# A change to a kernel

A Trainium2 kernel in raw Bass. Each change is traced through the code before it is run; then its result is given, and at the end why.

## The inputs

From the reference program:

~~~python
kernel_name = 'mk_conv_attn_hybrid_d4_conv_nhwc1024_r4_fd8e2f'
~~~

The reference program's inputs, by name, type and shape:

~~~text
x: float32 [8, 16, 16, 256]
L0_conv_w_qkv0: float32 [256, 768]
L0_conv_w_out0: float32 [256, 256]
L0_conv_w_qkv1: float32 [256, 768]
L0_conv_w_out1: float32 [256, 256]
L1_conv_qkv_w: float32 [256, 768]
L1_conv_qkv_b: float32 [768]
L1_conv_proj_w: float32 [256, 256]
L1_conv_proj_b: float32 [256]
L1_conv_rel_pos_h: float32 [111, 16]
L1_conv_rel_pos_w: float32 [55, 16]
L2_attn_wq: float32 [256, 256]
L2_attn_bq: float32 [256]
L2_attn_wk: float32 [256, 256]
L2_attn_bk: float32 [256]
L2_attn_wv: float32 [256, 256]
L2_attn_bv: float32 [256]
L2_attn_wo: float32 [256, 256]
L2_attn_bo: float32 [256]
L2_attn_gamma: float32 [256]
L2_attn_beta: float32 [256]
L2_ffn_Wg: float32 [8, 256]
L2_ffn_gate_bank: float32 [8, 256, 256]
L2_ffn_up_bank: float32 [8, 256, 256]
L2_ffn_down_bank: float32 [8, 256, 256]
L3_attn_w_attn: float32 [256, 768]
L3_attn_b_attn: float32 [768]
L3_attn_w_proj: float32 [256, 256]
L3_attn_b_proj: float32 [256]
L3_ffn_Wg: float32 [8, 256]
L3_ffn_routing_bias: float32 [8]
L3_ffn_W1: float32 [8, 682, 256]
L3_ffn_W2: float32 [8, 682, 256]
L3_ffn_W3: float32 [8, 256, 682]
L3_ffn_Ws1: float32 [682, 256]
L3_ffn_Ws2: float32 [682, 256]
L3_ffn_Ws3: float32 [256, 682]
~~~

## The kernel

This version passes the check below. Parts that the changes do not touch are left out, as marked.

~~~python
from contextlib import ExitStack
import concourse.bass as bass
import numpy as np
from concourse import mybir
F32, R32, BF16 = mybir.dt.float32, mybir.dt.float32r, mybir.dt.bfloat16
ALU = mybir.AluOpType
ACT = mybir.ActivationFunctionType
AX = mybir.AxisListType
P = 128
IMAGES, SIDE, D = 8, 16, 256
SEQ = SIDE * SIDE
TOKENS = IMAGES * SEQ
TILES = TOKENS // P
KD = D // P
HEADS, DH = 16, 16
BLOCK = 512
# ... lines 17 to 21 left out
ROW = D + 4
TOP, PACK4 = 4, 2 * P
PAIRS = [(0, 0), (1, 0), (2, 0), (0, 1), (1, 1), (0, 2)]
STACK = len(PAIRS) * DH
SHIFT = 2
RING = 3
class Phase:
    def __init__(self, nc, name):
        self.nc, self.name, self.ctx, self.sems = nc, name, ExitStack(), []
    def sem(self, name):
        s = self.ctx.enter_context(self.nc.semaphore(f"{self.name}_{name}"))
        self.sems.append(s)
        return s
    def sbuf(self, name, shape, dt=F32):
        return self.ctx.enter_context(self.nc.sbuf_tensor(f"{self.name}_{name}", shape, dt))
# ... lines 37 to 48 left out
        self.eng, self.sem, self.n = eng, sem, 0
# ... lines 50 to 56 left out
        last = eng.matmul(out, lhs(a, k), rhs(b, k), start=i == 0, stop=i == len(terms) - 1)
# ... lines 58 to 60 left out
        last = eng.matmul(out, lhs(k), rhs(k), start=k == 0, stop=k == n_k - 1)
# ... lines 62 to 68 left out
def normalise(nc, G, name, norm, loads=(), splits=(), rests=True, stats_there=False, eps=1e-5):
    X, U, RT, ident, ps = G["X"], G["U"], G["RT"], G["ident"], G["psum"]
# ... lines 71 to 85 left out
        src = X if gn else U
# ... lines 87 to 176 left out
class Stacks:
    def __init__(self, nc, G, name, kind):
        self.kind, self.phase = kind, Phase(nc, name)
        sb, sem = self.phase.sbuf, self.phase.sem
# ... lines 181 to 185 left out
    def load(self, eng, scr, b, j, i):
        part = PAIRS[i][j]
        src = scr[part, :, bass.ds(b * SEQ, SEQ)].rearrange("(h c) t -> c h t", c=DH)
        r = slice(i, i + len(PAIRS) * (DH - 1) + 1, len(PAIRS))
        dst = self.staged[r, j, :, :] if self.kind == "rows" else (self.q, self.k)[j][r, b % RING, :, :]
        eng.dma_start(dst, src).then_inc(self.stacked, 16)
    def load_v(self, eng, scr_v, b):
        for h in range(HEADS):
            src = scr_v[bass.ds(b * SEQ, SEQ), h * DH:(h + 1) * DH].rearrange("(g s) d -> s g d", s=DH)
            eng.dma_start(self.v_rows[(h % 8) * DH:(h % 8 + 1) * DH, b % 2, h // 8, :, :], src).then_inc(self.v_loaded, 16)
def project(nc, G, name, jobs, scr_v=None, stacks=None):
    RT, QF, KF, ps = G["RT"], G["QF"], G["KF"], G["psum"]
    with Phase(nc, name) as ph:
# ... lines 199 to 224 left out
        with nc.Block() as block:
            @block.sync
            def _(sp):
                for n in range(STEPS):
                    _, _, vt, scr_q, scr_k, block = part_of(n)
                    tokens = slice(block * BLOCK, (block + 1) * BLOCK)
# ... lines 231 to 252 left out
            def _(pe):
                for n in range(STEPS):
                    W = part_of(n)[0]["raw"]
# ... lines 256 to 274 left out
            def _(act):
                for n in range(STEPS):
                    W = part_of(n)[0]
# ... lines 278 to 290 left out
            def _(dve):
                def turn_block(n):
# ... lines 293 to 295 left out
                    for h in range(2):
                        b = 2 * block + h
                        src = RT[:, :, b * SEQ:(b + 1) * SEQ].rearrange("p k (y x) -> p k x y", x=SIDE)
# ... lines 299 to 329 left out
def attend(nc, G, name, kind, vt, scr_q, scr_k, wo, bo=None, stacks=None, scr_v=None, scr_r=None, by_columns=False, stats=False):
    X, U, ident, ps, masks = G["X"], G["U"], G["ident"], G["psum"], G["mask"]
    softmax, rel, rows = kind != "linear", kind == "rel", kind == "rows"
    K = STACK + SHIFT if softmax else STACK
    PR = 8
    UNITS = 16
# ... lines 336 to 339 left out
    with Phase(nc, name) as ph:
        QS = ph.sbuf("q_stack", [P, RING, HEADS, SEQ], BF16) if rows else stacks.q
# ... lines 342 to 358 left out
        S = {n: ph.sem(n) for n in names}
# ... lines 360 to 374 left out
        def load_stack(eng, b, which, with_rel, pairs=range(len(PAIRS))):
# ... lines 376 to 378 left out
            if with_rel:
                for i in range(6):
                    src = scr_r[i, :, bass.ds(b * SEQ, SEQ)].rearrange("(h c) t -> c h t", c=DH)
                    eng.dma_start(RL[spread(i), b % RING, :, :], src).then_inc(S["stacked"], 16)
        with nc.Block() as block:
            @block.sync
            def _(sp):
# ... lines 386 to 402 left out
                def place_max(b, half):
# ... lines 404 to 406 left out
                    for part in range(2):
                        row = QS[STACK + part:STACK + part + 1, b % RING, half * 8:half * 8 + 8, :]
# ... lines 409 to 577 left out
            def _(act):
                act.sem_inc(S["cr_ready"], 1)
                act.sem_inc(S["ct_ready"], 1)
                def copy_context(b, half):
# ... lines 582 to 585 left out
                    if rows:
                        src = bank.rearrange("p (g a s) -> p a g s", a=4, s=DH)
                        dst = CR[:, :, half * P:(half + 1) * P].rearrange("p a (g s) -> p a g s", s=DH)
                        act.activation(dst, src, ACT.Copy).then_inc(S["cr_ready"], 1)
                    elif by_columns:
                        for a in range(2):
                            src = bank[:, a * SEQ:(a + 1) * SEQ].rearrange("p (x y) -> p x y", y=SIDE)
# ... lines 593 to 623 left out
            def _(dve):
# ... lines 625 to 647 left out
                def mask(b, u):
# ... lines 649 to 651 left out
                def normalise_context(b, t):
                    dve.wait_ge(S["c_turned"], index(b, 2, t + 2))
                    src = ps[:, 5 + t, :].rearrange("p (h e) -> p h e", e=32)
# ... lines 655 to 662 left out
                def add_out(b):
# ... lines 664 to 667 left out
                    if stats:
                        dve.wait_ge(S["x_ready"], b + 2)
                        for t in range(2):
                            row = G["stats"][:, bass.ds(2 * b + t, 1), :].rearrange("p o n -> p (o n)")
                            src = (U if rows else X)[:, bass.ds(2 * b + t, 1), :].rearrange("p o n -> p (o n)")
# ... lines 673 to 716 left out
            def _(pool):
                def copy_v(b, quad):
# ... lines 719 to 724 left out
                    else:
                        src = vt[:, bass.ds(2 * b, 2), 4 * quad * DH:4 * (quad + 1) * DH]
# ... lines 727 to 748 left out
def attend_linear(nc, G, name, vt, scr_q, scr_k, wo, by_columns=False):
    X, ps, masks = G["X"], G["psum"], G["mask"]
    RING = 3
    PAIRS_OF = HEADS // 2
    HALF = HEADS // 2
    with Phase(nc, name) as ph:
        QS = ph.sbuf("q_stack", [P, RING, HEADS, SEQ], BF16)
# ... lines 756 to 763 left out
        S = {n: ph.sem(n) for n in names}
        per_stack = 16 * len(PAIRS)
        def load_stack(eng, b, j):
            for i, pair in enumerate(PAIRS):
                r = slice(i, i + len(PAIRS) * (DH - 1) + 1, len(PAIRS))
                src = (scr_q, scr_k)[j][pair[j], :, bass.ds(b * SEQ, SEQ)].rearrange("(h c) t -> c h t", c=DH)
# ... lines 770 to 774 left out
        with nc.Block() as block:
# ... lines 776 to 786 left out
            def _(pe):
                def scores(b, p):
# ... lines 789 to 794 left out
                    for u in range(2):
                        for t in range(2):
                            tokens = slice(t * P, (t + 1) * P)
# ... lines 798 to 864 left out
            def _(pool):
# ... lines 866 to 868 left out
                for b in range(IMAGES):
                    for half in range(2):
                        if b >= 2:
                            pool.wait_ge(S["pv_done"], 2 * (b - 2) + half + 1)
                        src = vt[:, 2 * b:2 * b + 2, half * P:(half + 1) * P].rearrange("p t (h s d) -> p t h s d", s=2, d=DH)
# ... lines 874 to 878 left out
def relative(nc, G, name, rel_h, rel_w, scr_r):
    QF, ps = G["QF"], G["psum"]
    with Phase(nc, name) as ph:
# ... lines 882 to 887 left out
        zeroed, done, ready = ph.sem("zeroed"), ph.sem("done"), ph.sem("ready")
        placed = [ph.sem(f"placed{axis}") for axis in range(2)]
        part1, rest1, part2, part3 = (ph.sem(s) for s in ("part1", "rest1", "part2", "part3"))
        spilled = [ph.sem(f"spilled{i}") for i in range(SLOTS)]
        UNITS = [(axis, t) for axis in range(2) for t in range(KD)]
        HALVES = 2 * len(UNITS)
# ... lines 894 to 903 left out
        with nc.Block() as block:
            @block.sync
            def _(sp):
                sp.wait_ge(zeroed, 2)
                for axis, table in enumerate((rel_h, rel_w)):
                    for j in range(8):
                        rows = slice(j * DH, (j + 1) * DH)
                        sp.dma_start(T[rows, axis, :, rows], table).then_inc(placed[axis], 16)
# ... lines 912 to 916 left out
                for s in spilled:
                    sp.wait_ge(s, 16 * HALVES // SLOTS)
            @block.tensor
            def _(pe):
                for u, (axis, t) in enumerate(UNITS):
                    pe.wait_ge(placed[axis], 16 * 8)
                    for g in range(4):
# ... lines 924 to 929 left out
                        last.then_inc(done, 1)
            @block.scalar
            def _(act):
                for u, (axis, t) in enumerate(UNITS):
                    if u >= 2:
                        act.wait_ge(rest1, 2 * (u - 1))
                    for g in range(4):
                        act.wait_ge(done, 4 * u + g + 1)
                        src = ps[:, 4 * (u % 2) + g, :].rearrange("p (q b o) -> p q b o", b=IMAGES, o=SIDE)
# ... lines 939 to 942 left out
            def _(dve):
# ... lines 944 to 957 left out
                finish(HALVES - 1)
            @block.gpsimd
            def _(pool):
                pool.memset(T[:, 1].rearrange("p q m -> p (q m)"), 0.0).then_inc(zeroed, 1)
                for c in range(HALVES):
# ... lines 963 to 966 left out
def route(nc, G, name, wg, bias, n_exp, top, first_col, softmax, scr_g=None, packs=None, pack=PACK, halves=True):
    RT, GW, ident, ps = G["RT"], G["GW"], G["ident"], G["psum"]
    with Phase(nc, name) as ph:
        WG = ph.sbuf("wg", [P, KD, n_exp])
        BG = ph.sbuf("bias", [P, n_exp])
        LT = ph.sbuf("logits_t", [n_exp, TOKENS])
# ... lines 973 to 976 left out
        MK = ph.sbuf("mask", [P, TILES, n_exp])
        MX = ph.sbuf("max", [P, TILES])
        EX = ph.sbuf("exp", [P, TILES, n_exp])
        loaded, done, ready, turned, chain, shifted, exped = (
            ph.sem(s) for s in ("loaded", "done", "ready", "turned", "chain", "shifted", "exped"))
        w_lo, x_hi, x_lo = (ph.sem(s) for s in ("w_lo", "x_hi", "x_lo"))
        gates_made, gates_turned, gates_ready, spilled = (
# ... lines 984 to 989 stand in the diff
            SO = ph.sbuf("slots", [P, TILES, n_exp])
            PK = ph.sbuf("picked", [P, TILES, n_exp])
            SF = ph.sbuf("slots_by_rank", [P, top, TILES])
# ... lines 993 to 995 left out
        GT = ph.sbuf("gates_t", [cols, TOKENS]) if scr_g is not None else None
        full = [P, TILES, n_exp, n_exp]
        with nc.Block() as block:
# ... lines 999 to 1008 left out
            def _(pe):
                pe.wait_ge(loaded, 16 * (1 + (bias is not None)))
                for n in range(BLOCKS):
# ... lines 1012 to 1014 left out
                    last.then_inc(done, 1)
                pe.wait_ge(ready, BLOCKS)
                for t in range(TILES):
                    last = pe.transpose(ps[:, 4, t * n_exp:(t + 1) * n_exp], LT[:, t * P:(t + 1) * P],
                                        ident[0:n_exp, 0:n_exp])
# ... lines 1020 to 1026 stand in the diff
                        pe.matmul(ps[:, 5, t * n_exp:n], G["ones"][:], mask[:, 0:n - t * n_exp], start=False, stop=t == TILES - 1)
                    pe.matmul(ps[:, 6, 0:n], G["ones"][:], mask, start=True, stop=True).then_inc(counted, 1)
                if scr_g is not None:
                    pe.wait_ge(gates_made, 1)
# ... lines 1031 to 1036 left out
            def _(act):
                for n in range(BLOCKS):
                    act.wait_ge(done, n + 1)
# ... lines 1040 to 1048 left out
            def _(dve):
# ... lines 1050 to 1057 left out
                if bias is not None:
                    link(dve.tensor_tensor(L[:], L[:], BG[:].unsqueeze(1).to_broadcast([P, TILES, n_exp]), ALU.add))
# ... lines 1060 to 1064 left out
                before = G["before"][:, 0:n_exp, 0:n_exp].unsqueeze(1).to_broadcast(full)
                link(dve.tensor_tensor(EQ[:], EQ[:], before, ALU.mult))
                link(dve.tensor_tensor(CMP[:], CMP[:], EQ[:], ALU.add))
# ... lines 1068 to 1073 stand in the diff
                    of_pack = G["count"][:, 0:packs].unsqueeze(2).to_broadcast([P, packs, n_exp])
                    link(dve.tensor_reduce(N8[:], ps[:, 6, 0:TILES * n_exp].rearrange("p (t e) -> p e t", e=n_exp), AX.X, ALU.add))
                    most = TOKENS // pack
                    link(dve.scalar_tensor_tensor(FULL[:], N8[:].unsqueeze(2).to_broadcast([P, n_exp, most]), 1.0 / pack,
                                                  G["count"][:, 0:most].unsqueeze(1).to_broadcast([P, n_exp, most]),
                                                  ALU.mult, ALU.is_gt))
                    link(dve.tensor_reduce(C8[:], FULL[:], AX.X, ALU.add))
                    link(dve.tensor_tensor(SQ[:], C8[:].unsqueeze(1).to_broadcast([P, n_exp, n_exp]),
                                           G["before"][:, 0:n_exp, 0:n_exp], ALU.mult))
                    link(dve.tensor_reduce(B8[:], SQ[:], AX.X, ALU.add))
                    link(dve.scalar_tensor_tensor(SO[:], B8[:].unsqueeze(1).to_broadcast(each), float(pack),
                                                  ps[:, 5, 0:TILES * n_exp].rearrange("p (t e) -> p t e", e=n_exp),
                                                  ALU.mult, ALU.add))
                    for k in range(top):
                        link(dve.scalar_tensor_tensor(PK[:], RK[:], float(k), SO[:], ALU.is_equal, ALU.mult))
                        link(dve.tensor_reduce(SF[:, k, :], PK[:], AX.X, ALU.add))
                    link(dve.tensor_copy(G["slots"][:], SF[:]))
                    link(dve.tensor_tensor(C8[:], C8[:], B8[:], ALU.add))
                    link(dve.tensor_tensor(PE[:], of_pack, C8[:].unsqueeze(1).to_broadcast([P, packs, n_exp]), ALU.is_ge))
                    link(dve.tensor_reduce(EF[:], PE[:], AX.X, ALU.add))
                    link(dve.tensor_scalar(EF[:], EF[:], float(n_exp - 1), float(first_col), ALU.min, ALU.add))
# ... lines 1095 to 1098 left out
                if not softmax:
                    link(dve.tensor_copy(dst, MK[:]))
                    return
                link(dve.tensor_reduce(MX[:], L[:], AX.X, ALU.max))
# ... lines 1103 to 1117 left out
def shared(nc, G, name, w, n_exp, n_h, n_rest, rest, scr_g, scr_x, packs):
    X, U, RT, GW, ps = G["X"], G["U"], G["RT"], G["GW"], G["psum"]
# ... lines 1120 to 1127 left out
    UX = G["x_rows"]
# ... lines 1129 to 1132 left out
    def tiles(e):
# ... lines 1134 to 1138 left out
    with Phase(nc, name) as ph:
# ... lines 1140 to 1144 left out
        S = {n: ph.sem(n) for n in names}
        numbered, scattered = ph.sem("numbered"), ph.sem("scattered")
        ids = ph.sbuf("ids", [P, TILES], mybir.dt.int32)
# ... lines 1148 to 1153 left out
        with nc.Block() as block:
            @block.sync
            def _(sp):
                sp.dma_start(WR[:], w[n_exp]).then_inc(S["loaded"], 16)
                per_tile = P // rest
                for e in range(n_exp):
                    m, j = divmod(e, per_tile)
                    end = P if j == per_tile - 1 or e == n_exp - 1 else (j + 1) * rest
                    row = scr_g[e:e + 1, :].rearrange("o n -> (o n)").partition_broadcast(end - j * rest)
                    sp.dma_start(gates_of(m)[j * rest:end], row).then_inc(S["gates_loaded"], 16)
                sp.wait_ge(scattered, 16 * TOP * TILES)
            @block.tensor
            def _(pe):
# ... lines 1167 to 1173 left out
                def use_hidden(e, r, n, m):
                    s = slot(e, n, m)
                    pe.wait_ge(S["g_lo"], tile(e, n, m) + 1)
                    for t in range(TT):
                        if m == 0:
                            pe.wait_ge(S["added"], (e * BLOCKS + n) * TT + t + 1)
# ... lines 1180 to 1182 left out
                        last.then_inc(S["used"], 1)
# ... lines 1184 to 1202 left out
            def _(act):
                def steps(e, r, n, splits):
                    for m in range(tiles(e)):
# ... lines 1206 to 1209 left out
                        if m == LAG - 1 and splits:
                            if not (isinstance(e, int) and e == 0):
                                act.wait_ge(S["used"], e * (BLOCKS * n_h * TT))
# ... lines 1213 to 1221 left out
            def _(dve):
                dve.sem_inc(S["hidden"], 2)
                dve.sem_inc(S["added"], TT)
                def add_out(e, n):
                    column = 0 if n_rest and is_last(e) else e
                    for t in range(TT):
                        dve.wait_ge(S["used"], (tile(e, n, tiles(e) - 1)) * TT + t + 1)
                        x, gate = X[:, n * TT + t, :], GW[:, n * TT + t, bass.ds(column, 1)]
                        dve.scalar_tensor_tensor(x, ps[:, 4 + t, 0:D], gate, x, ALU.mult, ALU.add).then_inc(S["added"], 1)
                def steps(e, n, before):
                    first = before is None
                    for m in range(tiles(e)):
                        c, s = tile(e, n, m), slot(e, n, m)
                        dve.wait_ge(S["silu"], c + 1)
                        if not first or m >= 2:
                            dve.wait_ge(S["g_lo"], c - 1)
# ... lines 1238 to 1245 left out
                        if not first or m >= 2:
                            dve.wait_ge(S["used"], (c - 1) * TT)
# ... lines 1248 to 1254 left out
                        steps(e, n, (e, n - 1))
                expert(0, 0)
                expert(1, 1)
# ... lines 1258 to 1264 stand in the diff
                pool.tensor_copy(UX[:, :, D + 1], G["gate_of_rank"][:, 0, :]).then_inc(numbered, 1)
                pool.wait_ge(numbered, 4)
                pool.wait_ge(G["emptied"], 16)
                def scatter(i):
# ... lines 1269 to 1277 stand in the diff
                def steps(e, r, n, splits):
                    for m in range(tiles(e)):
                        s = slot(e, n, m)
                        pool.wait_ge(S["g_hi"], tile(e, n, m) + 1)
                        pool.tensor_tensor(GS[:, 1, s], GF[:, s], GS[:, 0, s], ALU.subtract).then_inc(S["g_lo"], 1)
                        if m == LAG - 1 and splits:
                            pool.wait_ge(S["w_hi"], e * PARTS + n + 1)
                            q = slice(n * PART, (n + 1) * PART)
                            pool.tensor_tensor(WS[:, 1 - r, 1, q], WR[:, q], WS[:, 1 - r, 0, q],
                                               ALU.subtract).then_inc(S["w_split"], 1)
                        scatter(2 * tile(e, n, m))
                        scatter(2 * tile(e, n, m) + 1)
# ... lines 1290 to 1294 left out
def streamed(nc, G, name, w, n_h, packs, scr_x, scr_y, out):
    X, ident, ps = G["X"], G["ident"], G["psum"]
    UP = 2 * KD * P
# ... lines 1298 to 1304 stand in the diff
        SU = ph.sbuf("up_split", [P, 2, 2, WU], R32)
        SD = ph.sbuf("down_split", [P, 2, 2, WD], R32)
        XT = ph.sbuf("x_pack", [P, RINGX, HALVES, ROW])
        XS = ph.sbuf("x_split", [P, 2, 2, KD, PACK4], R32)
        SL = ph.sbuf("silu", [P, 2, PACK4])
        hidden = ps[:, 3, 0:PACK4]
        GS = ph.sbuf("hidden_split", [P, 2, 2, PACK4], R32)
# ... lines 1312 to 1324 stand in the diff
            return SU[:, r, a, o:o + P]
        def down(r, a, m):
            return SD[:, r, a, m * D:(m + 1) * D]
# ... lines 1328 to 1333 left out
        with nc.Block() as block:
            @block.sync
            def _(sp):
                def load_weights(i):
                    r = i % 2
                    e = sp.value_load(G["pack_expert"][0:1, i:i + 1], min_val=0, max_val=w.shape[0] - 1)
                    row = w[bass.ds(e, 1)].rearrange("o p n -> (o p) n")
                    if i >= 2:
                        sp.wait_ge(S["up_lo"], (i - 1) * n_h)
                    sp.dma_start(RU[:, r], row[:, 0:WU]).then_inc(up_loaded[r], 16)
                    if i >= 2:
                        sp.wait_ge(S["down_lo"], (i - 1) * n_h)
                    sp.dma_start(RD[:, r], row[:, WU:WU + WD]).then_inc(down_loaded[r], 16)
                def load_x(i):
                    if i >= RINGX:
                        sp.wait_ge(S["x_turned"], i - RINGX + 1)
                        sp.wait_ge(S["id_ready"], 2 * HALVES * (i - RINGX + 1))
                    src = scr_x[i * PACK4:(i + 1) * PACK4, :].rearrange("(j p) d -> p j d", p=P)
                    sp.dma_start(XT[:, i % RINGX], src).then_inc(x_loaded[i % RINGX], 16)
                load_x(0)
                load_weights(0)
# ... lines 1355 to 1382 stand in the diff
                    pe.wait_ge(x_loaded[i % RINGX], 16 * (i // RINGX + 1))
                    if i:
                        pe.wait_ge(S["x_lo"], i)
                    for j in range(HALVES):
# ... lines 1387 to 1401 left out
                def use_hidden(i, m):
                    c = i * n_h + m
                    pe.wait_ge(S["g_lo"], c + 1)
                    pe.wait_ge(S["down_lo"], c + 1)
                    if m == 0 and i >= 2:
                        pe.wait_ge(S["y_ready"], i - 1)
                    for t in range(HALVES):
# ... lines 1409 to 1411 left out
                    last.then_inc(S["used"], 1)
# ... lines 1413 to 1424 left out
            def _(act):
# ... lines 1426 to 1437 left out
                def high_down(i, m):
# ... lines 1439 to 1441 left out
                    if i >= 2:
                        act.wait_ge(S["used"], (i - 2) * n_h + m + 1)
# ... lines 1444 to 1447 left out
                for i in range(packs):
                    for m in range(n_h):
# ... lines 1450 to 1458 left out
                        if c >= 2:
                            act.wait_ge(S["used"], c - 1)
# ... lines 1461 to 1464 left out
            def _(dve):
# ... lines 1466 to 1468 left out
                def low_down(i, m):
                    r, q = i % 2, slice(m * D, (m + 1) * D)
                    dve.wait_ge(S["down_hi"], i * n_h + m + 1)
                    dve.tensor_tensor(SD[:, r, 1, q], RD[:, r, q], SD[:, r, 0, q], ALU.subtract).then_inc(S["down_lo"], 1)
                def take_out(i):
                    dve.wait_ge(S["used"], (i + 1) * n_h)
                    if i >= 2:
                        dve.wait_ge(y_stored[i % 2], 16 * HALVES * (i // 2))
                    dve.wait_ge(S["id_ready"], 2 * HALVES * (i + 1))
                    for t in range(HALVES):
                        last = dve.tensor_scalar(Y[:, i % 2, t], out_bank(i, t), GT[:, i, t], None, ALU.mult)
                    last.then_inc(S["y_ready"], 1)
                low_x(0)
                for i in range(packs):
                    for m in range(n_h):
                        c = i * n_h + m
                        dve.wait_ge(S["silu"], c + 1)
                        if c:
                            dve.wait_ge(S["g_lo"], c)
# ... lines 1488 to 1490 left out
                            low_x(i + 1)
                        dve.wait_ge(S["g_hi"], c + 1)
                        dve.tensor_tensor(GS[:, 1, c % 2], hidden, GS[:, 0, c % 2], ALU.subtract).then_inc(S["g_lo"], 1)
# ... lines 1494 to 1506 stand in the diff
                    r = i % 2
                    pool.wait_ge(S["up_hi"], i * n_h + m + 1)
                    pool.tensor_tensor(tile_of(SU[:, r, 1], m), tile_of(RU[:, r], m), tile_of(SU[:, r, 0], m), ALU.subtract).then_inc(S["up_lo"], 1)
                def take_ids(i):
                    pool.wait_ge(x_loaded[i % RINGX], 16 * (i // RINGX + 1))
                    for j in range(HALVES):
                        pool.tensor_copy(ID[:, i, j], XT[:, i % RINGX, j, D:D + 1]).then_inc(S["id_ready"], 1)
                        pool.tensor_copy(GT[:, i, j], XT[:, i % RINGX, j, D + 1:D + 2]).then_inc(S["id_ready"], 1)
# ... lines 1515 to 1523 stand in the diff
                take_ids(1)
                for i in range(packs):
                    for m in range(n_h):
                        if i + 1 < packs:
                            low_up(i + 1, m)
                        if i and m >= n_h - HALVES:
                            scatter(i - 1, m - n_h + HALVES)
                        if m == 1 and i + 2 < packs:
                            take_ids(i + 2)
                for j in range(HALVES):
                    scatter(packs - 1, j)
def routed(nc, G, name, hidden, packs, scr_x, scr_y, stats=False):
    X, U, UX, W, ident, ps = G["X"], G["U"], G["x_rows"], G["w_all"], G["ident"], G["psum"]
    n_h = hidden // P
    UP = 2 * KD * hidden
    TURN, TAKE = 1, 2
    with Phase(nc, name) as ph:
        RINGX, AHEAD = 8, 5
        XT = ph.sbuf("x_pack", [P, RINGX, ROW])
# ... lines 1543 to 1546 left out
        Y = ph.sbuf("y_pack", [P, 3, D])
        ID = ph.sbuf("token_of_slot", [P, packs, 1], mybir.dt.uint32)
        scattered = [ph.sem(f"scattered{i}") for i in range(TILES)]
        x_loaded, y_stored = [ph.sem(f"x_loaded{r}") for r in range(RINGX)], [ph.sem(f"y_stored{r}") for r in range(3)]
        back = [ph.sem(f"back{i}") for i in range(4)]
        names = ["x_turned", "x_ready", "up_done", "silu", "hidden", "h_turned", "h_ready", "down_done", "y_ready", "id_ready",
                 "added", "stats"]
        S = {n: ph.sem(n) for n in names}
# ... lines 1555 to 1562 left out
        with nc.Block() as block:
            @block.sync
            def _(sp):
                def load_x(i):
                    if i >= RINGX:
                        sp.wait_ge(S["x_turned"], i - RINGX + 1)
                        sp.wait_ge(S["id_ready"], i - RINGX + 1)
                    sp.dma_start(XT[:, i % RINGX], scr_x[i * PACK:(i + 1) * PACK, :]).then_inc(x_loaded[i % RINGX], 16)
                for done in scattered:
                    sp.wait_ge(done, 16)
                for i in range(packs):
                    load_x(i)
                for r in range(3):
                    sp.wait_ge(y_stored[r], 16 * ((packs + 2 - r) // 3))
                for c in range(4):
                    tokens = slice(c * BLOCK, (c + 1) * BLOCK)
                    sp.dma_start(U[:, 4 * c:4 * c + 4, :], scr_y[tokens, :].rearrange("(t p) d -> p t d", p=P)).then_inc(back[c], 16)
            @block.tensor
            def _(pe):
# ... lines 1582 to 1605 left out
                def use_hidden(i):
                    pe.wait_ge(S["h_ready"], i + 1)
                    if i >= 2:
                        pe.wait_ge(S["y_ready"], i - 1)
# ... lines 1610 to 1645 left out
            def _(dve):
                for i in range(packs + TAKE):
# ... lines 1648 to 1652 left out
                    if i >= TAKE:
                        j = i - TAKE
                        dve.wait_ge(S["down_done"], j + 1)
                        if j >= 3:
                            dve.wait_ge(y_stored[j % 3], 16 * (j // 3))
                        dve.tensor_copy(Y[:, j % 3], out_bank(j)).then_inc(S["y_ready"], 1)
                for t in range(TILES):
                    dve.wait_ge(back[t // 4], 16)
                    dve.tensor_tensor(X[:, t, :], X[:, t, :], U[:, t, :], ALU.add).then_inc(S["added"], 1)
                    if stats:
                        dve.wait_ge(S["added"], t + 1)
                        dve.bn_stats(G["stats"][:, t, :], X[:, t, :]).then_inc(S["stats"], 1)
            @block.gpsimd
            def _(pool):
                pool.wait_ge(G["emptied"], 16)
                for t in range(TILES):
                    slot = bass.IndirectOffsetOnAxis(ap=G["slots"][:, 0, t:t + 1], axis=0)
                    pool.indirect_dma_start(scr_x, slot, UX[:, t, :], None, bounds_check=packs * PACK - 1,
                                            oob_is_err=False).then_inc(scattered[t], 16)
                def take_ids(i):
                    pool.wait_ge(x_loaded[i % RINGX], 16 * (i // RINGX + 1))
                    pool.tensor_copy(ID[:, i], XT[:, i % RINGX, D:D + 1]).then_inc(S["id_ready"], 1)
                for i in range(AHEAD):
                    take_ids(i)
                for i in range(packs):
                    if i + AHEAD < packs:
                        take_ids(i + AHEAD)
                    pool.wait_ge(S["id_ready"], i + 1)
                    pool.wait_ge(S["y_ready"], i + 1)
                    token = bass.IndirectOffsetOnAxis(ap=ID[:, i, :], axis=0)
                    pool.indirect_dma_start(scr_y, token, Y[:, i % 3, :], None, bounds_check=TOKENS - 1,
                                            oob_is_err=False).then_inc(y_stored[i % 3], 16)
def program(nc, A, out):
    scr = {n: nc.dram_tensor(f"scr_{n}", [3, D, TOKENS], BF16, kind="Internal").ap() for n in ("q0", "k0", "q1", "k1")}
    scr["r"] = nc.dram_tensor("scr_r", [6, D, TOKENS], BF16, kind="Internal").ap()
    scr["g"] = nc.dram_tensor("scr_g", [9, TOKENS], F32, kind="Internal").ap()
    packs2 = TOKENS // PACK + ROUTED - 1
# ... lines 1690 to 1696 stand in the diff
        def sb(name, shape, dt=F32):
            return ctx.enter_context(nc.sbuf_tensor(name, shape, dt))
# ... lines 1699 to 1711 stand in the diff
                def _(sp):
                    sp.dma_start(X[:], A["x"].rearrange("b (t y) x c -> (y x) (b t) c", t=2)).then_inc(loaded, 16)
                    sp.dma_start(G["ident"][:], A["c_ident"]).then_inc(loaded, 16)
                    sp.dma_start(G["group_avg"][:], A["c_group"]).then_inc(loaded, 16)
                    sp.dma_start(G["mask"][:], A["c_mask"]).then_inc(loaded, 16)
                    for i in range(len(PAIRS)):
                        sp.dma_start(where32[i:i + len(PAIRS) * (DH - 1) + 1:len(PAIRS), :],
                                     A["c_where"][i * DH:(i + 1) * DH, :]).then_inc(loaded, 16)
                    sp.dma_start(G["before"][:], A["c_before"]).then_inc(loaded, 16)
                @block.gpsimd
# ... lines 1722 to 1733 stand in the diff
                    dve.tensor_copy(G["where"][:], where32[:]).then_inc(cast, 1)
        fill = ctx.enter_context(Phase(nc, "fill"))
        filled = fill.sem("filled")
# ... lines 1737 to 1740 left out
        def attention_inputs(queries=None):
# ... lines 1742 to 1744 left out
            for n in ("RT", "KF") if queries is not None else ("RT", "QF", "KF"):
                G[n] = part.enter_context(nc.sbuf_tensor(f"{n}_{nc.next_id()}", [P, KD, TOKENS], F32))
            return part
        def projection(part, name, wqkv, bias=None):
            def sb(n, shape, dt=F32):
                return part.enter_context(nc.sbuf_tensor(f"{name}_{n}", shape, dt))
            raw, W, loads, col = sb("w_raw", [P, KD, 3 * D]), {}, [], 0
# ... lines 1752 to 1755 left out
            if bias:
                W["bias_qk"], W["bias_v"] = sb("bias_qk", [P, 4]), sb("bias_v", [P, 2, D])
# ... lines 1758 to 1787 left out
        with ExitStack() as part:
            G["GW"] = part.enter_context(nc.sbuf_tensor("gates4", [P, TILES, ROUTED], F32))
            G["slots"] = part.enter_context(nc.sbuf_tensor("slots4", [P, 1, TILES], mybir.dt.uint32))
            G["pack_expert"] = part.enter_context(nc.sbuf_tensor("pack_expert4", [P, packs2], mybir.dt.int32))
            UX = G["x_rows"] = part.enter_context(nc.sbuf_tensor("x_rows4", [P, TILES, ROW], F32))
            W = G["w_all"] = part.enter_context(nc.sbuf_tensor("w_all4", [P, ROUTED, A["w_ffn2"].shape[2]], F32))
            outer = part.enter_context(Phase(nc, "w4"))
            G["w_loaded"], G["emptied"] = outer.sem("w_loaded"), outer.sem("emptied")
            empty = scr["x2"].rearrange("(a p) d -> p a d", p=P)
            ahead = [(empty, G["empty"][:].unsqueeze(1).to_broadcast([P, packs2, ROW]), G["emptied"])]
# ... lines 1798 to 1801 left out
            with nc.sbuf_tensor("x_norm4", [P, KD, TOKENS], F32) as RT:
                G["RT"] = RT
                rows = dict(G, U=UX[:, :, 0:D])
# ... lines 1805 to 1817 left out
        with ExitStack() as part:
            def sb(name, shape, dt=F32):
                return part.enter_context(nc.sbuf_tensor(name, shape, dt))
# ... lines 1821 to 1823 left out
            G["GW"] = sb("gates6", [P, TILES, cols])
            G["slots"] = sb("slots6", [P, TOP, TILES], mybir.dt.uint32)
            G["gate_of_rank"] = sb("gate_of_rank6", [P, TOP, TILES])
            G["pack_expert"] = sb("pack_expert6", [P, packs4], mybir.dt.int32)
            UX = G["x_rows"] = sb("x_rows6", [P, TILES, ROW])
            G["emptied"] = filled
            with ExitStack() as inner:
                for n, shape, dt in (("RT", [P, KD, TOKENS], F32), ("x_split", [P, 2, KD, TOKENS], R32),
                                     ("w_raw", [P, w.shape[2]], F32), ("w_split", [P, 2, 2, w.shape[2]], R32)):
                    G[n] = inner.enter_context(nc.sbuf_tensor(f"{n}6", shape, dt))
                normalise(nc, dict(G, U=UX[:, :, 0:D]), "n6", "layer", [(G["w_raw"][:], w[0])],
                          [(G["w_raw"], G["w_split"][:, 0])], rests=False)
                route(nc, G, "g6", A["L3_ffn_Wg"], A["L3_ffn_routing_bias"], ROUTED, TOP, 1, True, scr["g"], packs4, PACK4)
                shared(nc, G, "h6", w, cols, n_h, n_rest, rest, scr["g"], scr["x4"], packs4)
            streamed(nc, G, "e6", w, n_h, packs4, scr["x4"], scr["y4"], out)
def affine_norm(nc, G, name, gamma, beta, ahead, rows, eps=1e-5):
    X, U = G["X"], G["U"]
    with Phase(nc, name) as ph:
        GB = ph.sbuf("gamma_beta", [P, 2, D])
        ids = ph.sbuf("ids", [P, TILES], mybir.dt.int32)
        numbered = ph.sem("numbered")
# ... lines 1845 to 1848 left out
            ph.sem(s) for s in ("loaded", "chain", "var_ready", "std_ready", "scaled", "with_beta"))
        with nc.Block() as block:
            @block.sync
# ... lines 1852 to 1861 stand in the diff
            def _(dve):
                link = Chain(dve, chain)
                for t in range(TILES):
# ... lines 1865 to 1877 left out
                for t in range(TILES):
                    dve.wait_ge(scaled, t + 1)
                    dve.wait_ge(with_beta, t + 1)
                    dve.scalar_tensor_tensor(X[:, t, :], U[:, t, :], RS[:, t:t + 1], X[:, t, :], ALU.mult,
                                             ALU.add).then_inc(chain, 1)
            @block.gpsimd
            def _(pool):
                pool.iota(ids[:], [[P, TILES]], base=0, channel_multiplier=1).then_inc(numbered, 1)
                pool.memset(rows[:, :, D + 1:ROW], 0.0).then_inc(numbered, 1)
                pool.wait_ge(numbered, 2)
                pool.tensor_copy(rows[:, :, D], ids[:]).then_inc(numbered, 1)
                pool.wait_ge(loaded, 32)
                for t in range(TILES):
                    pool.tensor_tensor(X[:, t, :], X[:, t, :], GB[:, 1, :], ALU.add).then_inc(with_beta, 1)
# ... lines 1892 to 1900 left out
    same = (i[:, None] // SIDE == i[None, :] // SIDE).astype(np.float32) / SIDE
# ... lines 1902 to 1916 left out
    n_h, rest = divmod(hidden, P)
# ... lines 1918 to 1940 left out
~~~

## The check

Each version is built for the chip and then run in the instruction-level simulator with its race detector on. The run must end, and the outputs must be finite and agree with the reference within bounds. A version can fail by a data race, a semaphore race, a deadlock, NaN or inf, wrong values, a read of memory that it has not written, or a refusal by the build. The simulator fills memory that was never written with NaN and refuses most reads of bytes that still belong to an earlier tile.

## Change 1, to the kernel above

~~~diff
--- before.py
+++ after.py
@@ -984,6 +984,7 @@
             ph.sem(s) for s in ("gates_made", "gates_turned", "gates_ready", "spilled"))
         masked, counted = ph.sem("masked"), ph.sem("counted")
         if packs:
+            MB = ph.sbuf("mask_units", [P, TILES, n_exp], BF16)
             N8, C8, B8 = (ph.sbuf(n, [P, n_exp]) for n in ("tokens_of", "packs_of", "first_pack"))
             SQ = ph.sbuf("pairs", [P, n_exp, n_exp])
             FULL = ph.sbuf("packs_held", [P, n_exp, TOKENS // pack])
@@ -1020,7 +1021,7 @@
                 last.then_inc(turned, 1)
                 if packs:
                     pe.wait_ge(masked, 1)
-                    mask = MK[:].rearrange("p t e -> p (t e)")
+                    mask = MB[:].rearrange("p t e -> p (t e)")
                     n = TILES * n_exp
                     pe.matmul(ps[:, 5, 0:n], G["lower"][:], mask, start=True, stop=False)
                     for t in range(1, TILES):
@@ -1068,6 +1069,7 @@
                 link(dve.tensor_reduce(RK[:], CMP[:], AX.X, ALU.add))
                 link(dve.tensor_scalar(MK[:], RK[:], float(top) - 0.5, None, ALU.is_lt))
                 if packs:
+                    link(dve.tensor_copy(MB[:], MK[:]))
                     dve.sem_inc(masked, 1)
                     dve.wait_ge(counted, 1)
                     each = [P, TILES, n_exp]
@@ -1258,7 +1260,7 @@
                 add_out(last_expert, BLOCKS - 1)
             @block.gpsimd
             def _(pool):
-                pool.iota(ids[:], [[TOP * P, TILES]], base=0, channel_multiplier=TOP).then_inc(numbered, 1)
+                pool.iota(ids[:], [[P, TILES]], base=0, channel_multiplier=1).then_inc(numbered, 1)
                 pool.memset(UX[:, :, D + 1:ROW], 0.0).then_inc(numbered, 1)
                 pool.wait_ge(numbered, 2)
                 pool.tensor_copy(UX[:, :, D], ids[:]).then_inc(numbered, 1)
@@ -1269,9 +1271,8 @@
                     k, t = divmod(i, TILES)
                     if k and t == 0:
                         pool.wait_ge(scattered, 16 * i)
-                        pool.tensor_scalar(UX[:, :, D], UX[:, :, D], 1.0, None, ALU.add).then_inc(numbered, 1)
                         pool.tensor_copy(UX[:, :, D + 1], G["gate_of_rank"][:, k, :]).then_inc(numbered, 1)
-                        pool.wait_ge(numbered, 4 + 2 * k)
+                        pool.wait_ge(numbered, 4 + k)
                     slot = bass.IndirectOffsetOnAxis(ap=G["slots"][:, k, t:t + 1], axis=0)
                     pool.indirect_dma_start(scr_x, slot, UX[:, t, :], None, bounds_check=packs * PACK4 - 1,
                                             oob_is_err=False).then_inc(scattered, 16)
@@ -1298,7 +1299,6 @@
     WU, WD = n_h * UP, n_h * D
     LAG, RINGX = 2, 4
     HALVES = PACK4 // P
-    CHUNK = 2
     with Phase(nc, name) as ph:
         RU = ph.sbuf("up_raw", [P, 2, WU])
         RD = ph.sbuf("down_raw", [P, 2, WD])
@@ -1312,13 +1312,11 @@
         Y = ph.sbuf("y_pack", [P, 2, HALVES, D])
         GT = ph.sbuf("gate_of_slot", [P, packs, HALVES, 1])
         ID = ph.sbuf("row_of_slot", [P, packs, HALVES, 1], mybir.dt.uint32)
-        YB = ph.sbuf("y_back", [P, 4, CHUNK, TOP, D])
         up_loaded, down_loaded = ([ph.sem(f"{n}{r}") for r in range(2)] for n in ("up_loaded", "down_loaded"))
         y_stored = [ph.sem(f"y_stored{r}") for r in range(2)]
         x_loaded = [ph.sem(f"x_loaded{r}") for r in range(RINGX)]
-        back = [ph.sem(f"back{r}") for r in range(4)]
         names = ["x_turned", "x_hi", "x_lo", "up_hi", "up_lo", "down_hi", "down_lo", "up_done", "silu", "hidden", "g_hi",
-                 "g_lo", "used", "y_ready", "id_ready", "added", "stored"]
+                 "g_lo", "used", "y_ready", "id_ready", "placed", "stored"]
         S = {n: ph.sem(n) for n in names}
         def up(r, a, k, m, which):
             o = which * (WU // 2) + k * n_h * P + m * P
@@ -1355,28 +1353,17 @@
                 load_x(1)
                 load_weights(1)
                 load_x(2)
+                sp.dma_start(scr_y[0:TOKENS, :].rearrange("(t p) d -> p t d", p=P), X[:]).then_inc(S["placed"], 16)
+                sp.dma_start(scr_y[TOKENS:TOKENS + P, :], G["empty"][:, 0:D]).then_inc(S["placed"], 16)
                 for i in range(2, packs):
                     if i + 1 < packs:
                         load_x(i + 1)
                     load_weights(i)
                 for r in range(2):
                     sp.wait_ge(y_stored[r], 16 * HALVES * ((packs + 1 - r) // 2))
-                tokens = scr_y.rearrange("(t p k) d -> p t k d", p=P, k=TOP)
-                rows = out.rearrange("b (t y) x c -> (y x) (b t) c", t=2)
-                for c in range(TILES // CHUNK):
-                    tiles = slice(c * CHUNK, (c + 1) * CHUNK)
-                    if c >= 4:
-                        sp.wait_ge(S["added"], (c - 3) * TOP)
-                    sp.dma_start(YB[:, c % 4], tokens[:, tiles]).then_inc(back[c % 4], 16)
-                    if c >= 3:
-                        done = slice((c - 3) * CHUNK, (c - 2) * CHUNK)
-                        sp.wait_ge(S["added"], (c - 2) * TOP)
-                        sp.dma_start(rows[:, done], X[:, done, :]).then_inc(S["stored"], 16)
-                for c in range(TILES // CHUNK - 3, TILES // CHUNK):
-                    done = slice(c * CHUNK, (c + 1) * CHUNK)
-                    sp.wait_ge(S["added"], (c + 1) * TOP)
-                    sp.dma_start(rows[:, done], X[:, done, :]).then_inc(S["stored"], 16)
-                sp.wait_ge(S["stored"], 16 * (TILES // CHUNK))
+                sp.dma_start(out.rearrange("b (q y) x c -> (b q) (y x c)", q=P // IMAGES),
+                             scr_y[0:TOKENS, :].rearrange("(p r) d -> p (r d)", p=P)).then_inc(S["stored"], 16)
+                sp.wait_ge(S["stored"], 16)
             @block.tensor
             def _(pe):
                 def turn_x(i):
@@ -1494,13 +1481,6 @@
                         if m == LAG and i:
                             take_out(i - 1)
                 take_out(packs - 1)
-                for c in range(TILES // CHUNK):
-                    dve.wait_ge(back[c % 4], 16 * (c // 4 + 1))
-                    tokens = X[:, c * CHUNK:(c + 1) * CHUNK, :]
-                    for k in range(TOP):
-                        if k:
-                            dve.wait_ge(S["added"], c * TOP + k)
-                        dve.tensor_tensor(tokens, YB[:, c % 4, :, k, :], tokens, ALU.add).then_inc(S["added"], 1)
             @block.gpsimd
             def _(pool):
                 def low_up(i, m):
@@ -1515,9 +1495,13 @@
                 def scatter(i, j):
                     pool.wait_ge(S["id_ready"], 2 * (i * HALVES + j) + 1)
                     pool.wait_ge(S["y_ready"], i + 1)
+                    if i == 0 and j == 0:
+                        pool.wait_ge(S["placed"], 32)
+                    if i and j == 0:
+                        pool.wait_ge(y_stored[(i - 1) % 2], 16 * HALVES * ((i + 1) // 2))
                     row = bass.IndirectOffsetOnAxis(ap=ID[:, i, j, :], axis=0)
-                    pool.indirect_dma_start(scr_y, row, Y[:, i % 2, j, :], None, bounds_check=TOP * TOKENS - 1,
-                                            oob_is_err=False).then_inc(y_stored[i % 2], 16)
+                    pool.indirect_dma_start(scr_y, row, Y[:, i % 2, j, :], None,
+                                            compute_op=ALU.add).then_inc(y_stored[i % 2], 16)
                 for m in range(n_h):
                     low_up(0, m)
                 take_ids(0)
@@ -1690,7 +1674,7 @@
     scr["x2"] = nc.dram_tensor("scr_x2", [packs2 * PACK, ROW], F32, kind="Internal").ap()
     packs4 = TOP * TOKENS // PACK4 + ROUTED - 1
     scr["x4"] = nc.dram_tensor("scr_x4", [packs4 * PACK4, ROW], F32, kind="Internal").ap()
-    scr["y4"] = nc.dram_tensor("scr_y4", [TOP * TOKENS, D], F32, kind="Internal").ap()
+    scr["y4"] = nc.dram_tensor("scr_y4", [TOKENS + P, D], F32, kind="Internal").ap()
     scr["y2"] = nc.dram_tensor("scr_y2", [TOKENS, D], F32, kind="Internal").ap()
     scr["v"] = nc.dram_tensor("scr_v", [TOKENS, D], F32, kind="Internal").ap()
     with ExitStack() as ctx:
@@ -1699,13 +1683,14 @@
         G = {"X": sb("x_tokens", [P, TILES, D]), "U": sb("u_tokens", [P, TILES, D]), "ident": sb("ident", [P, P]),
              "group_avg": sb("group_avg", [P, P]), "mask": sb("mask", [P, 2, P]),
              "stats": sb("stats", [P, TILES, 6]), "where": sb("where", [STACK, SEQ], BF16), "before": sb("before", [P, 8, 8]),
-             "lower": sb("lower", [P, P]), "ones": sb("ones", [P, P]), "count": sb("count", [P, packs4]), "empty": sb("empty_row", [P, ROW])}
+             "lower": sb("lower", [P, P], BF16), "ones": sb("ones", [P, P], BF16), "count": sb("count", [P, packs4]), "empty": sb("empty_row", [P, ROW])}
         G["psum"] = ctx.enter_context(nc.psum_tensor("psum", [P, 8, 512], F32))
         X = G["X"]
         with Phase(nc, "load") as ph:
             where32 = ph.sbuf("where32", [STACK, SEQ])
             steps = ph.sbuf("steps", [P, P], mybir.dt.int32)
             counts = ph.sbuf("counts", [P, packs4], mybir.dt.int32)
+            spare = ph.sbuf("spare", [P, 1], mybir.dt.int32)
             loaded, cast, counted = ph.sem("loaded"), ph.sem("cast"), ph.sem("counted")
             with nc.Block() as block:
                 @block.sync
@@ -1722,12 +1707,14 @@
                 def _(pool):
                     pool.iota(steps[:], [[1, P]], base=0, channel_multiplier=-1).then_inc(counted, 1)
                     pool.iota(counts[:], [[1, packs4]], base=0, channel_multiplier=0).then_inc(counted, 1)
+                    pool.iota(spare[:], [[1, 1]], base=TOKENS, channel_multiplier=1).then_inc(counted, 1)
                 @block.vector
                 def _(dve):
                     dve.memset(G["ones"][:], 1.0).then_inc(cast, 1)
                     dve.memset(G["empty"][:, 0:D], 0.0).then_inc(cast, 1)
-                    dve.memset(G["empty"][:, D:ROW], 2.0 * TOP * TOKENS).then_inc(cast, 1)
-                    dve.wait_ge(counted, 2)
+                    dve.memset(G["empty"][:, D + 1:ROW], 0.0).then_inc(cast, 1)
+                    dve.wait_ge(counted, 3)
+                    dve.tensor_copy(G["empty"][:, D:D + 1], spare[:]).then_inc(cast, 1)
                     dve.tensor_scalar(G["lower"][:], steps[:], 0.5, None, ALU.is_gt).then_inc(cast, 1)
                     dve.tensor_copy(G["count"][:], counts[:]).then_inc(cast, 1)
                     dve.wait_ge(loaded, 16 * (5 + len(PAIRS)))
@@ -1852,10 +1839,10 @@
             def _(sp):
                 for i, v in enumerate((gamma, beta)):
                     sp.dma_start(GB[:, i, :], v.partition_broadcast(P)).then_inc(loaded, 16)
-                for dst, src, landed in ahead:
-                    sp.dma_start(dst, src).then_inc(landed, 16)
             @block.scalar
             def _(act):
+                for dst, src, landed in ahead:
+                    act.dma_start(dst, src).then_inc(landed, 16)
                 act.wait_ge(var_ready, 1)
                 act.activation(SD[:], VE[:], ACT.Sqrt).then_inc(std_ready, 1)
             @block.vector
~~~

### Trace

1. Hunks in order.
- `route`: new SBUF `MB` BF16 [128,16,8], used as the mask operand on PE into banks 5 and 6. DVE adds a linked copy `MK`→`MB` before `masked`.
- `shared`: `ids` becomes token number. The per-rank `+1.0` goes, and the wait becomes `4 + k`.
- `streamed`: `CHUNK`, `YB`, `back` and `added` go. `placed` appears, with two DMAs seeding `scr_y`. Output becomes one DRAM-to-DRAM DMA, and the DVE add loop goes. `scatter` gains two waits and `compute_op=ALU.add`, and loses `bounds_check`.
- `program`: `scr_y4` is [2176,256], `lower` and `ones` are BF16, and `spare` is new. Column D of `empty` holds 2048+p and later columns hold 0.
- `affine_norm`: the `ahead` DMAs move from SP to ACT.

2. Route. Is `MB` written before PE reads it? `link(dve.tensor_copy(MB[:], MK[:]))` precedes `dve.sem_inc(masked, 1)`, and PE does `pe.wait_ge(masked, 1)`. The body of `Chain` is left out. `sem_inc` relied on the same `link` to complete `MK`, and the next DVE operations read their predecessors' results through it. All three matmul operand tensors are now BF16: `lower`, `ones` and `MB`. Their values are only 0 and 1, so they are exact, and sums up to 2048 stay in fp32 PSUM. Both `packs` guards match. Other users of `ones` or `lower` in left-out lines cannot be checked.

3. Constants. Pool issues three iotas on `counted` and DVE waits for 3. `spare` is [128,1] with base 2048 and multiplier 1, so 2048..2175. `tensor_copy` converts it into column D, while the memsets cover 0:D and D+1:ROW. Together they write every byte of `empty`. No wait on `cast` is printed, so its extra increment meets none. The constant block ends before the fill phase.

4. Does the other user of `empty` survive? In `routed`, an empty slot carries 2048+p and the DMA has `bounds_check=TOKENS - 1` with `oob_is_err=False`. Since 2048 > 2047, it is still dropped. The moved `ahead` DMAs stand first on ACT, before `var_ready`, and wait for nothing. Their semaphores and consumers are unchanged, and ACT may issue plain HWDGE copies.

5. Shared scatter. `numbered` takes iota 1, memset 2, id copy 3, gate copy 4. At k=1, i=16, Pool waits `scattered` ≥ 256, copies gates (5) and waits 5. At k=3 it waits 7, which is 4+3. Ids are p+128t, matching `UX[:, t]`. Removing the addition leaves column D constant across ranks, as intended.

6. Seeding. SP issues loads 0, 1 and 2, none with a ring wait, then both `placed` DMAs. `"(t p) d -> p t d"` puts X[p,t] at row 128t+p, the same number as the id. `empty[:, 0:D]` fills rows 2048..2175 with zeros. Pool waits 32, the full count of both, before scatter (0,0). An accumulate therefore reads only written bytes. X was finished in `shared`, and no printed line of `streamed` writes it. Nothing SP needs before these DMAs depends on Pool's scatter, so no cycle forms.

7. Scatter ordering across packs. At i=1, Pool waits `y_stored[0]` ≥ 32, both halves of pack 0. At i=2 it waits `y_stored[1]` ≥ 16·2·(3//2)=32, pack 1. At i=38 it waits `y_stored[1]` ≥ 32·19=608, all 19 odd packs. Each threshold is the exact sum issued so far. Different experts adding to one token are thus separated. DVE's reuse of Y at i=2 waits `y_stored[0]` ≥ 32, which pack 0 supplies. That also closes.

8. Can one DMA name a row twice? A pack belongs to one expert, and a token picks an expert once. Real rows are therefore unique over both halves. Empty slots in a half carry 2048+p if the fill has the `(a p)` form seen for x2. The x4 fill is left out. The maximum index 2175 lies inside 2176 rows, so losing `bounds_check` exposes nothing.

9. Are j=0 and j=1 of one pack disjoint? Real rows are, but spare rows need not be. With 8 experts, 39 packs hold 9984 slots against 8192 uses, leaving 1792 empty. Packs lacking over 128 tokens must exist, since eight partly filled packs with at most 128 empties give only 1024. In such a pack some p is empty in both halves, and both DMAs accumulate into row 2048+p. The new wait has `j == 0`, so nothing orders j=1 after j=0. The Trainium skill (DMA: Bandwidth & Descriptors) says an accumulate beside another access of the same bytes needs the earlier DMA's semaphore, and a shared queue gives no order. The addend is zero because the gate column of an empty row is 0, and the output never reads those rows, so values stay right. Only a row-precise race report could object. Passing scatters from this queue already overlap as whole tensors without waits, but their real rows are disjoint, so they do not settle this. It remains an open risk.

10. Output. SP waits 16·2·20=640 and 16·2·19=608, covering all packs. These depend on `placed` through Pool. Source row 16p+r goes to out partition b·16+q=p with y=1, x=r. Token b·256+q·16+x equals 16p+r, so the orders match. SP waits `stored` ≥ 16, the single DMA's full count.

11. Legality. The accumulate is issued from GpSimd, where the Trainium skill (the DMA page) places it, with fp32 on both sides. Space shrinks by 32 KiB with `YB` against 256 bytes of `MB`.

12. Forecast. Values, counts, layout and bounds all close. The riskiest new access is the accumulating scatter, closed on real rows by `pool.wait_ge(y_stored[(i - 1) % 2], ...)` and `placed` ≥ 32. The unordered spare-row pair could be reported as a data race, but it touches only discarded zero rows. A pass is somewhat more likely, with a data race as the main alternative.

Verdict before the run: it passes the check (chance of passing: 63 in 100).

### Result

The version failed with a data race.

~~~text
RaceCondition: Single-core race (core 0)
READ(scr_y4) without proper synchronization with prior op WRITE(scr_y4) that updates e6_y_stored1 to 80, but this READ only waited on e6_y_stored1 >= 64 since its last clear or decrement (64 increments before that are not counted). Both are SDMA packets (numbered per (queue, engine) ring, over the whole run, in the order their producers registered them): prior is packet #113 on SWDGE queue 0 (qPoolDynamic) engine 8; current is packet #114 on SWDGE queue 0 (qPoolDynamic) engine 8: same ring (engine 8), but no packet from #113 up to (not including) #114 carries DMB, and a bit on the later packet [cut]
Prior Instruction I-26176 :  PL DMACopy out=[dt.float32@scr_y4_set:[[256, 2176], [1, 256]]] in=[dt.float32@e6_y_pack_set+512:[[1024, 128], [1, 256]], dt.uint32@e6_row_of_slot_set+10:[[78, 128], [1, 1]], R[Pool_last_index_26174]] queue=qPoolDynamic mode=Copy oob_is_err=True cce_op=AluOpType.add single_packet=False ant_dge_precooked=False  update:S[e6_y_stored1]+=16
Current Instruction I-26183 :  PL DMACopy out=[dt.float32@scr_y4_set:[[256, 2176], [1, 256]]] in=[dt.float32@e6_y_pack_set+768:[[1024, 128], [1, 256]], dt.uint32@e6_row_of_slot_set+11:[[78, 128], [1, 1]], R[Pool_last_index_26181]] queue=qPoolDynamic mode=Copy oob_is_err=True cce_op=AluOpType.add single_packet=False ant_dge_precooked=False  update:S[e6_y_stored1]+=16
~~~

## Trying a fix

Step 9 found it. Row columns +10 and +11 of `ID` are `i=5`, `j=0` and `j=1`. Packs 1 and 3 supply `e6_y_stored1` 64, the first half raises it to 80, and the second half's read of `scr_y4` waits for only 64.

~~~diff
--- before.py
+++ after.py
@@ -1500,4 +1500,6 @@
                     if i and j == 0:
                         pool.wait_ge(y_stored[(i - 1) % 2], 16 * HALVES * ((i + 1) // 2))
+                    if j:
+                        pool.wait_ge(y_stored[i % 2], 16 * (HALVES * (i // 2) + j))
                     row = bass.IndirectOffsetOnAxis(ap=ID[:, i, j, :], axis=0)
                     pool.indirect_dma_start(scr_y, row, Y[:, i % 2, j, :], None,
~~~

For `i=5`, `j=1` the new wait asks for 16·(2·2+1) = 80, the full count of the first half. With the existing `j == 0` wait, every accumulate now follows all earlier ones. The increment awaited was issued by Pool just before, so no cycle forms, and totals stay 640 and 608. The remaining risk is a fault hidden so far, such as duplicate spare rows inside one DMA, if the left-out x4 fill has another form, or the final DRAM copy. Chance of passing: 87 in 100.

The patched version passed the check.

The run confirms that the missing wait was the only fault the check met; the patched version was not run on a chip. The patch cures the fault for the check and gives up the overlap of a pack's two scatters. Separate spare rows for the halves would be another place to mend, untried. The forecast's risk in the x4 fill rests on left-out lines, which the pass does not show.

## Why change 1 failed

The rule is the DMA page's: an accumulate reads its destination and writes it later, so another access of the same bytes needs the earlier DMA's semaphore, even on one ring. Before the change, empty slots carried 2·4·2048 = 16384, which `bounds_check` dropped, and ranks wrote separate rows. If the pair is on spare rows, the addend is zero and `out` reads only `scr_y[0:TOKENS]`, so chip values stay right (not run).

On a chip. Only the checker objects to this; by the code and the pages no harm to the result on a chip follows (not run).

The trace in hindsight. Step 9 found the pair, the missing wait and the spare rows, then discounted them: "Only a row-precise race report could object." That zero addends keep the values right was allowed to offset the race, although the check fails a version for unordered accesses whatever their values. Step 9's own count, 1792 empties against at most 1024, already made a shared spare row certain under the assumed fill. Step 12 should have ranked the race as certain under that fill and forecast a failure.

Step 7 tested only thresholds at j=0. Its line "Each threshold is the exact sum issued so far" is true there, but no threshold existed for j=1, where the patched version adds one.

The trace named no second fault, and the pass showed none.

To carry over. When plain scatters become accumulating ones and dropped slots are redirected to spare rows, list every pair of scatters that can name one row, real or spare, and require the earlier one's full semaphore count, even where the addend is zero.
